# A change to a kernel

A Trainium2 kernel in raw Bass. Each change is traced through the code before it is run; then its result is given, and at the end why.

## The inputs

From the reference program:

~~~python
kernel_name = 'mk_vit_tower_postln_d4_tok_img256_r4_822c09'
~~~

The reference program's inputs, by name, type and shape:

~~~text
x: float32 [16, 3, 96, 96]
L0_tok_W: float32 [64, 768]
L0_tok_b: float32 [64]
L0_attn_ln_w: float32 [64]
L0_attn_ln_b: float32 [64]
L0_attn_Wu: float32 [64, 128]
L0_attn_bu: float32 [128]
L0_attn_Wv: float32 [64, 128]
L0_attn_bv: float32 [128]
L0_attn_Wbase: float32 [64, 128]
L0_attn_bbase: float32 [128]
L0_attn_q_w: float32 [1, 128]
L0_attn_q_b: float32 [1, 128]
L0_attn_k_w: float32 [1, 128]
L0_attn_k_b: float32 [1, 128]
L0_attn_w_rel: float32 [2047]
L0_attn_Wo: float32 [128, 64]
L0_attn_bo: float32 [64]
L0_ffn_gate_w: float32 [64, 8]
L0_ffn_gate_b: float32 [8]
L0_ffn_w1: float32 [8, 64, 256]
L0_ffn_b1: float32 [8, 256]
L0_ffn_w2: float32 [8, 256, 64]
L0_ffn_b2: float32 [8, 64]
L1_attn_nu_log: float32 [64]
L1_attn_theta_log: float32 [64]
L1_attn_gamma_log: float32 [64]
L1_attn_B_re: float32 [64, 64]
L1_attn_B_im: float32 [64, 64]
L1_attn_C_re: float32 [64, 64]
L1_attn_C_im: float32 [64, 64]
L1_ffn_router_w: float32 [8, 64]
L1_ffn_w1: float32 [8, 64, 64]
L1_ffn_b1: float32 [8, 64]
L1_ffn_w2: float32 [8, 64, 64]
L1_ffn_b2: float32 [8, 64]
L2_attn_Wq: float32 [64, 64]
L2_attn_Wk: float32 [64, 64]
L2_attn_Wv: float32 [64, 64]
L2_attn_Wo: float32 [64, 64]
L2_ffn_gamma: float32 [64]
L2_ffn_beta: float32 [64]
L2_ffn_Wr: float32 [64, 8]
L2_ffn_br: float32 [8]
L2_ffn_W1: float32 [8, 64, 128]
L2_ffn_b1: float32 [8, 128]
L2_ffn_W2: float32 [8, 128, 64]
L2_ffn_b2: float32 [8, 64]
L3_attn_W: float32 [64, 64]
L3_ffn_W1: float32 [64, 256]
L3_ffn_b1: float32 [256]
L3_ffn_Wg: float32 [256, 8]
L3_ffn_bg: float32 [8]
L3_ffn_Wd: float32 [8, 256, 64]
L3_ffn_bd: float32 [8, 64]
~~~

## The kernel

This version passes the check below. Parts that the changes do not touch are left out, as marked.

~~~python
from contextlib import ExitStack
import numpy as np
import concourse.bass as bass
from concourse import mybir
ALU = mybir.AluOpType
ACT = mybir.ActivationFunctionType
AX = mybir.AxisListType.X
F32 = mybir.dt.float32
BF16 = mybir.dt.bfloat16
I32 = mybir.dt.int32
P = 128
IMAGES, SIDE, PATCH, CHANNELS = 16, 96, 16, 3
POS = (SIDE // PATCH) ** 2
TOK = IMAGES * POS
D = 64
HALF = TOK // 2
TT, NT = 96, HALF // 96
PER = IMAGES // 2
IN_K = CHANNELS * PATCH * PATCH // P
E = 8
CAP = -(-5 * TOK // (4 * E))
MPE = 1024
HEADS, DH, TOP = 4, 16, 8
SPAD = 40
QT = 5
FT = 5
NEG = -1.0e30
EPS = 1e-5
FMAX = 3.4028234e38
PI = float(np.pi)
WIDTHS = [
# ... lines 32 to 45 left out
OFF = {}
# ... lines 47 to 50 left out
WCOLS = _at
GROUPS = {"tok": ("tok_w", "gamma_log"), "a0": ("bu", "bo_row"), "f0": ("gate_w", "w1_0"), "f0b": ("w2_0", "w2_0"),
          "cen": ("lru_c1", "b2_2"), "r1": ("lru_b1", "w1_1"), "r2": ("wq2", "w1_2"), "r3": ("W3", "Wd")}
CONST_WIDTHS = [("ident", P), ("ident2", P), ("centre", P), ("mean", 2), ("rope_c", POS), ("rope_s", POS), ("sign", 1),
                ("first", E)]
COFF = {}
# ... lines 57 to 60 left out
CCOLS = _at
BCONST_WIDTHS = [("ones_tri", 2 * TT), ("ident", P), ("id2", D), ("selk", QT * P)]
BOFF = {}
_at = 0
for _name, _w in BCONST_WIDTHS:
    BOFF[_name] = (_at, _at + _w)
    _at += _w
BCOLS = _at
SEL1, SEL2 = 2 * E * P, E * P
SEMS = """tok_w const bconst sels maskk patch0 patch1 patch2 patch3 patch4 patch5
w_a0 w_f0 w_f0b w_cen w_r1 w_r2 w_r3
rows_c wo_c cen_c rows_zero still topped replaced filled idrep
acc sq xc var sd rs bc hp xn
dve_step act_step pool_step
lru_exp lru_ang lru_sin lru_tab
proj_base proj_base_sw proj_v proj_u silu_base silu_v silu_u rope_in q_ready k_ready qk_done kern_ready ctx_done uc_ready
logits exp_in exp_out onehot counted comb_split comb_turned comb_t ctf_ready gates z_done act_out gated y_done
guard_read guarded
lru_u lru_w
k_done q_done v2_done q_hi q_parts k_parts k_bounce k_bcast v2_ready score_mm score_red exp2_in exp2_out
prob2 prob2_t prob2_copied ctx2_done ctx2_ready
# ... lines 82 to 84 left out
def tower(nc, patches, weights, consts, bconsts, sels, maskk, scratch, out):
    with ExitStack() as ctx:
        def sb(name, shape, dt=F32):
            return ctx.enter_context(nc.sbuf_tensor(name, shape, dt))
        S = {n: ctx.enter_context(nc.semaphore(n)) for n in SEMS}
        X = sb("patch_sb", [P, IN_K, TOK])
        WT = sb("weights_sb", [P, WCOLS])
        CT = sb("consts_sb", [P, CCOLS])
        BT = sb("bconsts_sb", [P, BCOLS], BF16)
        SL = sb("selectors", [P, SEL1 + SEL2], BF16)
        def w(name, rows=P, r0=0):
            a, b = OFF[name]
            return WT[r0:r0 + rows, a:b]
        def c(name, rows=P, r0=0):
            a, b = COFF[name]
            return CT[r0:r0 + rows, a:b]
        def cb(name, rows=P, r0=0):
            a, b = BOFF[name]
            return BT[r0:r0 + rows, a:b]
        HP = sb("h", [P, HALF])
        XN = sb("xn", [P, HALF])
        XC = sb("centred", [P, HALF])
        SQ = sb("squares", [P, HALF])
        SD = sb("std", [P, 4 * NT])
        RS = sb("rstd", [TT, 4 * NT])
        eps = sb("eps", [P, 2])
        ones = sb("ones", [1, HALF])
        csum = sb("row_sums", [P, 32])
        U, B1, B2 = (sb(n, [P, TOK]) for n in ("u_sb", "base_sb", "base_sw_sb"))
        V = sb("v_sb", [P, 8, P])
        QP, QS, KP, KS = (sb(n, [P, TOK]) for n in ("qp", "qs", "kp", "ks"))
        QF, KF = sb("q_rot", [P, TOK]), sb("k_rot", [P, TOK])
        ST, KT = sb("s_biased", [P, 8, POS]), sb("kernel_T", [P, 8, POS])
        UC = sb("u_ctx", [P, TOK])
        lg = sb("logits_sb", [P, 2 * NT, E])
        ex = sb("exp_sb", [P, 2 * NT, E])
        t8 = [sb(f"gate_tmp{i}", [P, 2 * NT, E]) for i in range(4)]
# ... lines 122 to 126 left out
        CTF = sb("combine_parts_T32", [P, HALF])
        idle_in = sb("idle_operand", [P, 512], BF16)
        RING, GRING = 8, 4
        HR = sb("hidden", [P, RING, 2, HALF])
        HG = sb("hidden_gated", [P, GRING, 2, HALF])
        RY = sb("guard_y", [P, HALF])
# ... lines 133 to 142 left out
        WC, WS = sb("lru_wc", [P, TOK]), sb("lru_ws", [P, TOK])
        QA = sb("q_parts12", [P, QT * P], BF16)
        QB = sb("q_part3_sel", [P, QT * P], BF16)
        q2b = sb("q2_tmp", [D, QT * P], BF16)
        qres = sb("q_rest", [P, QT * P])
        KB = sb("k_parts_img", [P, POS * D], BF16)
        k1f = sb("k_rest", [TT, NT * P])
        kp3 = sb("k_parts_tok", [TT, 3, NT * P], BF16)
        SC = sb("scores", [P, QT, HEADS, SPAD])
        REP = sb("scores_rest", [P, QT, HEADS, SPAD])
        PR = sb("probs", [P, QT, HEADS, 64])
        top = sb("top8", [P, QT, HEADS, 8])
        d20 = [sb(f"row_stat{i}", [P, QT * HEADS]) for i in range(2)]
        PT = sb("probs_T", [P, 2, QT * P])
        VB = sb("v_blockdiag", [P, 2, IMAGES, 2 * DH])
        CX = sb("ctx2_sb", [P, HALF])
        XT = sb("x3_T", [P, HALF])
# ... lines 160 to 162 left out
        ET = sb("probs3_T", [POS, 8, P])
        HB = sb("h_by_image", [POS, PER, P])
        HH = HR[:, 0:2, :, :].rearrange("p c h n -> p c (h n)")
        G3 = sb("gates3_T", [E, FT, P])
        YM = X[:, :, :].rearrange("p k t -> p (k t)")[:, 0:FT * E * D].rearrange("p (i e d) -> p i e d", e=E, d=D)
        YR = sb("y3_sum", [P, FT, D])
        R = sb("residual", [P, FT, D])
        stat = sb("ln_stat_sb", [P, FT, 6])
        mv = sb("ln_mean_var", [P, FT, 2])
        O = sb("out_sb", [P, FT, D])
        warm = sb("table_warm", [1, 32])
        PS = ctx.enter_context(nc.psum_tensor("ps", [P, 8, 512], F32))
        ZA, ZB, G, YB, MB = 0, 2, 4, 6, 7
        def two(bank, rows=P, r0=0):
            return PS[r0:r0 + rows, bank:bank + 2, 0:HALF]
        def flat2(bank, n, rows=P):
            return PS[0:rows, bank:bank + 2, :].rearrange("p b f -> p (b f)")[:, 0:n]
        def halves(ap):
            return ap.rearrange("p (h n) -> p h n", h=2)
        psY = PS[:, YB, 0:HALF]
        psVar = PS[0:TT, G, 0:2 * NT]
        psBC = PS[:, G + 1, 0:HALF]
        psBC2 = PS[:, G, 0:HALF]
        psL = PS[0:TT, MB, 0:2 * NT * E].rearrange("p (i e) -> p i e", e=E)
        psN = PS[0:TT, MB, 64:64 + 2 * NT * E].rearrange("p (i e) -> p i e", e=E)
        psCT = PS[0:6 * E, MB, 128:128 + HALF // 2].bitcast(BF16)
        def cols(t):
            return slice(t * TT, (t + 1) * TT)
        def rows(h):
            return slice(h * 64, h * 64 + 64)
        def img(b):
            return (b % 2) * 64, b // 2
        FFN = {0: (2 * E, lambda ch: ch // 2), 1: (E // 2, lambda ch: ch), 2: (E, lambda ch: ch)}
        BASE = {0: 0, 1: 2 * E, 2: 2 * E + E // 2}
        GBASE = {0: 0, 1: E, 2: E + E // 2}
        CHUNKS = 2 * E + E // 2 + E
        block = ctx.enter_context(nc.Block())
        @block.sync
        def _(sp):
            def load(group, sem):
                a, b = OFF[GROUPS[group][0]][0], OFF[GROUPS[group][1]][1]
                sp.dma_start(WT[:, a:b], weights[:, a:b]).then_inc(S[sem], 16)
            load("tok", "tok_w")
            for k in range(IN_K):
                sp.dma_start(X[:, k, :], patches[k]).then_inc(S[f"patch{k}"], 16)
            sp.dma_start(CT[:, :], consts).then_inc(S["const"], 16)
            load("a0", "w_a0")
            load("cen", "w_cen")
            load("f0", "w_f0")
            sp.dma_start(BT[:, :], bconsts).then_inc(S["bconst"], 16)
            sp.wait_ge(S["rows_zero"], 3)
            sp.dma_start(SL[0:6 * E, :], sels).then_inc(S["sels"], 16)
            load("f0b", "w_f0b")
            load("r1", "w_r1")
            sp.dma_start(KB[112:120, :], maskk).then_inc(S["maskk"], 16)
            for g in ("r2", "r3"):
                load(g, "w_" + g)
            for part in range(3):
                sp.wait_ge(S["k_parts"], part + 1)
                sp.dma_start(scratch[part].rearrange("(g p) e -> p g e", p=TT),
                             kp3[:, part, :].rearrange("p (g e) -> p g e", e=D)).then_inc(S["k_bounce"], 16)
            sp.wait_ge(S["k_bounce"], 3 * 16)
            sp.dma_start(KB[64:64 + 3 * IMAGES, :],
                         scratch.rearrange("a (b n) e -> (a b) (n e)", b=IMAGES)).then_inc(S["k_bcast"], 16)
            sp.wait_ge(S["hp"], 8 + FT)
            for i in range(4):
                at = (i // 2) * HALF + (i % 2) * P
                sp.dma_start(out[at:at + P, :], O[:, i, :]).then_inc(S["stored"], 16)
            for h in range(2):
                sp.dma_start(out[h * HALF + 2 * P:(h + 1) * HALF, :], O[32 * h:32 * h + 32, 4, :]).then_inc(S["stored"], 16)
            sp.wait_ge(S["stored"], 6 * 16)
        @block.gpsimd
        def _(pool):
            steps = [0]
            def link(ins):
                steps[0] += 1
                ins.then_inc(S["pool_step"], 1)
                pool.wait_ge(S["pool_step"], steps[0])
            def gates32(n):
                pool.wait_ge(S["comb_t"], n + 1)
                pool.tensor_copy(CTF[0:6 * E, :], CT3[0:6 * E, :]).then_inc(S["ctf_ready"], 1)
            fills = [(eps[:, 0:1], EPS), (eps[:, 1:2], EPS * EPS), (ones[:, :], 1.0), (SC[:, :, :, :], NEG), (PR[:, :, :, SPAD:64], 0.0), (VB[:, :, :, :], 0.0),
                     (warm[:, :], 0.0), (rr[:, :], 1.0),
                     (mv[:, :, :], 1.0)]
            for n, (t, value) in enumerate(fills):
                pool.memset(t, value).then_inc(S["filled"], 1)
            pool.wait_ge(S["filled"], len(fills))
            pool.wait_ge(S["lru_exp"], 2)
            link(pool.tensor_scalar(par[:, 4:5], par[:, 2:3], 1.0 / (2 * PI), None, ALU.mult))
            link(pool.tensor_copy(kint[:, :], par[:, 4:5]))
            link(pool.tensor_copy(par[:, 7:8], kint[:, :]))
            hi = float(np.float32(6.28125))
            link(pool.tensor_scalar(par[:, 4:5], par[:, 7:8], -hi, par[:, 2:3], ALU.mult, ALU.add))
            link(pool.tensor_scalar(par[:, 4:5], par[:, 7:8], -(2 * PI - hi), par[:, 4:5], ALU.mult, ALU.add))
            pool.tensor_scalar(par[:, 4:5], par[:, 4:5], 3.1415925, -3.1415925, ALU.min, ALU.max)\
                .then_inc(S["lru_ang"], 1)
            link(pool.memset(ck[:, 0:1], 1.0))
            link(pool.memset(sk[:, 0:1], 0.0))
            link(pool.memset(rr[:, 0:TOK:POS], 0.0))
            pool.wait_ge(S["bconst"], 16)
            pool.tensor_copy(KB[0:64, :].rearrange("p (s e) -> p s e", s=POS),
                             cb("id2", 64).unsqueeze(1).to_broadcast([64, POS, D])).then_inc(S["idrep"], 1)
            pool.wait_ge(S["idrep"], 1)
            pool.tensor_copy(QB[64:120, :], cb("selk", 56, 64)).then_inc(S["idrep"], 1)
            pool.wait_ge(S["idrep"], 2)
            gates32(0)
            pool.wait_ge(S["lru_sin"], 2)
            link(pool.tensor_scalar(rr[:, :], rr[:, :], par[:, 1:2], None, ALU.mult))
            link(pool.tensor_copy(sk[:, 1:2], par[:, 5:6]))
            link(pool.tensor_scalar(tt1[:, 0:1], par[:, 6:7], par[:, 6:7], -2.0, ALU.mult, ALU.mult))
            link(pool.tensor_scalar(ck[:, 1:2], tt1[:, 0:1], 1.0, None, ALU.add))
            known = 1
            while known < POS - 1:
                n = min(known, POS - 1 - known)
                cz, sz = ck[:, known:known + 1], sk[:, known:known + 1]
                cj, sj = ck[:, 1:n + 1], sk[:, 1:n + 1]
                new = slice(known + 1, known + n + 1)
                link(pool.tensor_scalar(tt1[:, 0:n], sj, sz, None, ALU.mult))
                link(pool.tensor_scalar(tt2[:, 0:n], sj, cz, None, ALU.mult))
                link(pool.tensor_scalar(ck[:, new], cj, cz, None, ALU.mult))
                link(pool.tensor_scalar(sk[:, new], cj, sz, None, ALU.mult))
                link(pool.tensor_tensor(ck[:, new], ck[:, new], tt1[:, 0:n], ALU.subtract))
                link(pool.tensor_tensor(sk[:, new], sk[:, new], tt2[:, 0:n], ALU.add))
                known += n
            pool.tensor_scalar(Cin[:, :], ck[:, :], par[:, 3:4], None, ALU.mult).then_inc(S["lru_tab"], 1)
            pool.tensor_scalar(Sin[:, :], sk[:, :], par[:, 3:4], c("sign"), ALU.mult, ALU.mult).then_inc(S["lru_tab"], 1)
            pool.tensor_scalar(Cout[:, :], ck[:, :], c("sign"), None, ALU.mult).then_inc(S["lru_tab"], 1)
            pool.tensor_scalar(Sout[:, :], sk[:, :], -1.0, None, ALU.mult).then_inc(S["lru_tab"], 1)
            gates32(1)
            gates32(2)
        @block.tensor
        def _(pe):
            mm = pe.matmul
            def idle(n, bank):
                for _ in range(n):
                    mm(PS[:, bank, :], idle_in[:, 0:P], idle_in[:, :], start=True, stop=True)
            def variance(k):
                idle(1, ZA)
                pe.wait_ge(S["sq"], k + 1)
                for t in range(NT):
                    last = mm(psVar[:, 2 * t:2 * t + 2], SQ[:, cols(t)], c("mean"), start=True, stop=True)
                last.then_inc(S["var"], 1)
            def broadcast(dst, at):
                for t in range(NT):
                    for h in range(2):
                        last = mm(dst[rows(h), cols(t)], RS[:, at + 2 * t + h:at + 2 * t + h + 1].to_broadcast([TT, D]),
                                  c("ident", TT)[:, 0:TT], start=True, stop=True)
                last.then_inc(S["bc"], 1)
            def spread(k):
                idle(2, ZA)
                pe.wait_ge(S["rs"], k + 1)
                broadcast(psBC, 0)
                idle(2, ZA)
            def residual(name, stop=False):
                mm(psY, c(name), HP[:, :], start=True, stop=stop, skip_group_check=True)
            def logits(n, src, weight):
                for t in range(NT):
                    last = mm(PS[0:TT, MB, 2 * E * t:2 * E * (t + 1)], src[:, cols(t)], w(weight), start=True, stop=True)
                last.then_inc(S["logits"], 1)
            def ffn(n, src):
                chunks, gate_of = FFN[n]
                w1 = w(f"w1_{n}").rearrange("p (c f) -> p c f", f=P)
                w2 = w(f"w2_{n}").rearrange("p (c d) -> p c d", d=D)
                sel = (SL[:, 0:SEL1] if n != 1 else SL[:, SEL1:SEL1 + SEL2]).rearrange("p (g h f) -> p g h f", h=2, f=P)
                def up(ch):
                    z = ZA if ch % 2 == 0 else ZB
                    if ch >= 2:
                        pe.wait_ge(S["act_out"], BASE[n] + ch - 1)
                    for h in range(2):
                        last = mm(PS[:, z + h, 0:HALF], w1[rows(h), ch, :], src[rows(h), :], start=True, stop=True)
                    last.then_inc(S["z_done"], 1)
                def gate(g, before):
                    for h in range(2):
                        if before > 0:
                            pe.wait_ge(S["gated"], 2 * (BASE[n] + before - 1) + h + 1)
                        mm(PS[:, G + h, 0:HALF], sel[:, g, h, :], CT3[:, :], start=True, stop=True)\
                            .then_inc(S["gates"], 1)
                def down(ch):
                    pe.wait_ge(S["gated"], 2 * (BASE[n] + ch) + 2)
                    for h in range(2):
                        last = mm(PS[rows(h), YB, 0:HALF], w2[:, ch, :], HG[:, ch % GRING, h, :],
                                  start=False, stop=(ch == chunks - 1), skip_group_check=True)
                    last.then_inc(S["y_done"], 1)
# ... lines 346 to 348 left out
                if n == 0:
# ... lines 350 to 353 left out
                    for k in range(2 * NT - 1):
                        later = 2 * NT - 1 - k
                        last = mm(psN[:, k + 1:2 * NT, :], tri[:, 0, :],
                                  ohb[:, k, :].unsqueeze(1).to_broadcast([TT, later, E]),
                                  start=False, stop=(later == 1), skip_group_check=True)
                    last.then_inc(S["counted"], 1)
                for ch in range(early[0], early[1]):
                    up(ch)
                idle(2, G)
                pe.wait_ge(S["comb_split"], n + 1)
                for t in range(NT):
                    last = pe.transpose(psCT[:, cols(t)], comb3[:, 2 * t:2 * t + 2, :].rearrange("p i e -> p (i e)"),
                                        cb("ident", TT)[:, 0:TT])
                last.then_inc(S["comb_turned"], 1)
                if n == 1:
                    residual("ident2")
                if n == 2:
                    residual("ident")
                pe.wait_ge(S["comb_t"], n + 1)
                pe.wait_ge(S["sels"], 16)
                for ch in range(chunks):
                    if ch == 0 or gate_of(ch) != gate_of(ch - 1):
                        gate(gate_of(ch), ch)
                    if ch == 0:
                        pe.wait_ge(S["ctf_ready"], n + 1)
                        mm(psY, w(f"b2_{n}"), CTF[:, :], start=(n == 0), stop=False, skip_group_check=True)
                    if ch > 0:
                        down(ch - 1)
                    if early[1] + ch < chunks:
                        up(early[1] + ch)
                down(chunks - 1)
            pe.wait_ge(S["still"], 1)
            pe.wait_ge(S["rows_c"], 2)
            pe.wait_ge(S["filled"], 3)
            mm(psY, w("tok_b_row", 1), ones[0:1, :], start=True, stop=False, skip_group_check=True)
            tokw = w("tok_w").rearrange("p (k d) -> p k d", k=IN_K)
            for k in range(IN_K):
                pe.wait_ge(S[f"patch{k}"], 16)
                for h in range(2):
                    last = mm(PS[rows(h), YB, 0:HALF], tokw[:, k, :], X[:, k, h * HALF:(h + 1) * HALF],
                              start=False, stop=(k == IN_K - 1), skip_group_check=True)
            last.then_inc(S["acc"], 1)
            for j in range(2):
# ... lines 397 to 435 left out
            pe.wait_ge(S["silu_u"], 1)
            pe.wait_ge(S["wo_c"], 1)
            pe.wait_ge(S["hp"], 1)
            residual("ident")
            mm(psY, w("bo_row", 1), ones[0:1, :], start=False, stop=False, skip_group_check=True)
            pe.wait_ge(S["uc_ready"], 1)
            for h in range(2):
                last = mm(PS[rows(h), YB, 0:HALF], w("Wo"), UC[:, h * HALF:(h + 1) * HALF],
                          start=False, stop=True, skip_group_check=True)
            last.then_inc(S["acc"], 1)
            variance(1)
            pe.wait_ge(S["xc"], 2)
            pe.wait_ge(S["w_f0"], 16)
            logits(0, XC, "gate_w")
            spread(1)
            pe.wait_ge(S["w_f0b"], 16)
            pe.wait_ge(S["hp"], 2)
            ffn(0, HP)
            pe.wait_ge(S["guard_read"], 1)
            residual("ident")
            pe.wait_ge(S["guarded"], 1)
            mm(psY, c("centre"), RY[:, :], start=False, stop=True, skip_group_check=True).then_inc(S["acc"], 1)
            variance(2)
            spread(2)
            pe.wait_ge(S["w_r1"], 16)
            pe.wait_ge(S["hp"], 3)
            for bank, name in ((ZA, "lru_b1"), (ZB, "lru_b2")):
                for h in range(2):
                    last = mm(PS[:, bank + h, 0:HALF], w(name)[rows(h), :], HP[rows(h), :], start=True, stop=True)
                last.then_inc(S["lru_u"], 1)
            pe.wait_ge(S["cen_c"], 1)
            residual("ident")
            idle(9, MB)
            for which, (name, src) in enumerate((("lru_c1", WC), ("lru_c2", WS))):
                pe.wait_ge(S["lru_w"], which + 1)
                for h in range(2):
                    last = mm(PS[rows(h), YB, 0:HALF], w(name), src[:, h * HALF:(h + 1) * HALF],
                              start=False, stop=(which == 1), skip_group_check=True)
            last.then_inc(S["acc"], 1)
            variance(3)
            pe.wait_ge(S["xc"], 4)
            logits(1, XC, "router_w")
            spread(3)
            pe.wait_ge(S["hp"], 4)
            ffn(1, HP)
            variance(4)
            spread(4)
            pe.wait_ge(S["w_r2"], 16)
            pe.wait_ge(S["hp"], 5)
            for t in range(NT):
                last = mm(PS[0:TT, ZA, t * P:(t + 1) * P], HP[:, cols(t)], w("wk"), start=True, stop=True)
            last.then_inc(S["k_done"], 1)
            for h in range(2):
                last = mm(PS[:, ZB + h, 0:HALF], w("wq2")[rows(h), :],
                          HP[rows(h), :].rearrange("p (b n) -> p n b", n=POS), start=True, stop=True)
            last.then_inc(S["q_done"], 1)
            for b8 in range(PER):
                for hp in range(2):
                    for h in range(2):
                        last = mm(PS[hp * 64:hp * 64 + POS, G + h, b8 * 32:(b8 + 1) * 32],
                                  HP[rows(h), b8 * POS:(b8 + 1) * POS],
                                  w("wv2")[rows(h), hp * 32:(hp + 1) * 32], start=True, stop=True)
            last.then_inc(S["v2_done"], 1)
            residual("ident")
            idle(8, MB)
            pe.wait_ge(S["q_parts"], 3)
            idle(4, MB)
            pe.wait_ge(S["idrep"], 2)
            pe.wait_ge(S["maskk"], 16)
            pe.wait_ge(S["k_bcast"], 16)
            n = 0
            for j in range(QT):
                for g in range(j + 1):
                    keys = min(8, POS - 8 * g)
                    if n >= 4:
                        pe.wait_ge(S["score_red"], n - 3)
                    k2 = 120 if g == j else 112
                    mm(PS[:, n % 4, 0:keys * D].rearrange("p (s e) -> p s e", e=D), QA[:, j * P:(j + 1) * P],
                       cb("id2").unsqueeze(1).to_broadcast([P, keys, D]), start=True, stop=False)
                    mm(PS[:, n % 4, 0:keys * D], QB[0:k2, j * P:(j + 1) * P],
                       KB[0:k2, g * 8 * D:(g * 8 + keys) * D], start=False, stop=True).then_inc(S["score_mm"], 1)
                    n += 1
            pe.wait_ge(S["score_red"], n)
            idle(7, MB)
            pe.wait_ge(S["topped"], QT * HEADS)
            idle(7, MB)
            pe.wait_ge(S["replaced"], QT * HEADS)
            idle(7, MB)
            pe.wait_ge(S["exp2_in"], 1)
# ... lines 525 to 536 left out
            for b8 in range(PER):
                for pair in range(2):
                    for h in range(2):
                        src = PT[:, pair, :].rearrange("p (j h n b) -> p h b j n", j=QT, h=2, b=8)
                        last = mm(PS[h * 64 + pair * 32:h * 64 + pair * 32 + 32, MB, b8 * SPAD:(b8 + 1) * SPAD]
                                  .rearrange("p (j n) -> p j n", j=QT),
                                  VB[:, pair, h * PER + b8, :], src[:, h, b8], start=True, stop=True)
            last.then_inc(S["ctx2_done"], 1)
            idle(2, ZA)
            pe.wait_ge(S["ctx2_ready"], 1)
            mm(psY, w("wo2"), CX[:, :], start=False, stop=True, skip_group_check=True).then_inc(S["acc"], 1)
            variance(5)
            pe.wait_ge(S["rs"], 6)
            broadcast(psBC2, 2 * NT)
            spread(5)
            pe.wait_ge(S["xn"], 2)
            logits(2, XN, "Wr")
            pe.wait_ge(S["hp"], 6)
            ffn(2, XN)
            variance(6)
            spread(6)
            pe.wait_ge(S["w_r3"], 16)
            pe.wait_ge(S["hp"], 7)
            mm(PS[:, ZB, 0:HALF], w("W3"), HP[:, :], start=True, stop=True).then_inc(S["x3_done"], 1)
            for b8 in range(PER):
                last = pe.transpose(PS[0:POS, G + b8 // 4, (b8 % 4) * P:(b8 % 4 + 1) * P],
                                    HP[:, b8 * POS:(b8 + 1) * POS], c("ident"))
            last.then_inc(S["h3_t"], 1)
            residual("ident")
            pe.wait_ge(S["x3_ready"], 1)
            for b8 in range(PER):
# ... lines 568 to 589 left out
            spread(7)
            pe.wait_ge(S["hp"], 8)
            w13 = w("w1_3").rearrange("p (c f) -> p c f", c=2)
            for ch in range(2):
# ... lines 594 to 597 left out
            def tok3(i, ch):
                return HH[:, ch, i * P:min(TOK, (i + 1) * P)]
            def n3(i):
                return P if i < 4 else 64
# ... lines 602 to 609 left out
            for i in range(FT):
                for ch in range(2):
                    last = mm(PS[0:n3(i), MB, i * E:(i + 1) * E], tok3(i, ch), w("Wg")[:, ch * E:(ch + 1) * E],
                              start=(ch == 0), stop=(ch == 1))
            last.then_inc(S["logits"], 1)
            wd = w("Wd").rearrange("p (c f) -> p c f", c=2)
            for i in range(FT):
# ... lines 617 to 632 left out
        def _(act):
            steps = [0]
            def link(ins):
                steps[0] += 1
                ins.then_inc(S["act_step"], 1)
                act.wait_ge(S["act_step"], steps[0])
            def square(k, sem, count):
                act.wait_ge(S[sem], count)
                act.activation(SQ[:, :], psY, ACT.Square).then_inc(S["sq"], 1)
                act.wait_ge(S["var"], k + 1)
                if k == 5:
                    act.activation(SD[0:TT, 2 * NT:4 * NT], psVar, ACT.Sqrt, bias=eps[0:TT, 1:2], scale=1.0 + EPS)\
                       .then_inc(S["sd"], 1)
                act.activation(SD[0:TT, 0:2 * NT], psVar, ACT.Sqrt, bias=eps[0:TT, 0:1]).then_inc(S["sd"], 1)
            tables = [0]
            def table(func):
                tables[0] += 1
                act.activation(warm[:, tables[0]:tables[0] + 1], warm[:, 0:1], func)
            def hidden(n, func, chunk):
                for ch in chunk:
                    at = BASE[n] + ch
                    act.wait_ge(S["z_done"], at + 1)
                    if at >= RING:
                        act.wait_ge(S["gated"], 2 * (at - RING) + 2)
                    act.activation(HR[:, at % RING, :, :], two(ZA if ch % 2 == 0 else ZB), func,
                                   bias=w(f"b1_{n}")[:, ch:ch + 1]).then_inc(S["act_out"], 1)
# ... lines 659 to 665 left out
            act.activation(par[:, 6:7], par[:, 4:5], ACT.Sin, scale=0.5).then_inc(S["lru_sin"], 1)
            act.wait_ge(S["filled"], 9)
            table(ACT.Sqrt)
            square(0, "acc", 1)
            table(ACT.Silu)
            act.wait_ge(S["w_a0"], 16)
            act.wait_ge(S["proj_base"], 1)
            act.activation(halves(B1[:, :]), two(ZA), ACT.Silu, bias=w("bbase")).then_inc(S["silu_base"], 1)
            act.wait_ge(S["proj_base_sw"], 1)
            act.activation(halves(B2[:, :]), two(G), ACT.Silu, bias=w("bbase_sw")).then_inc(S["silu_base"], 1)
# ... lines 676 to 719 left out
            table(ACT.Gelu)
            act.wait_ge(S["w_r2"], 16)
            hidden(2, ACT.Gelu, range(1))
            act.wait_ge(S["exp_in"], 3)
# ... lines 724 to 754 left out
            act.wait_ge(S["g3_turned"], 2)
            act.activation(G3[:, 4, 0:64], PS[0:E, MB, 0:64], ACT.Copy).then_inc(S["g3_ready"], 1)
            act.wait_ge(S["ln_aggr"], FT)
            act.activation(SD[:, 0:FT], mv[:, :, 1], ACT.Sqrt, bias=eps[:, 0:1]).then_inc(S["sd"], 1)
        @block.vector
        def _(dve):
            steps = [0]
            def step(ins):
                steps[0] += 1
                ins.then_inc(S["dve_step"], 1)
            def sync():
                dve.wait_ge(S["dve_step"], steps[0])
            def link(ins):
                step(ins)
                sync()
            def centre_rows(a, parts, groups, sem):
                x = WT[0:parts, a:a + groups * D].rearrange("p (g d) -> p g d", d=D)
                link(dve.tensor_reduce(csum[0:parts, 0:groups], x, AX, ALU.add))
                sums = csum[0:parts, 0:groups].unsqueeze(2).to_broadcast([parts, groups, D])
                dve.scalar_tensor_tensor(x, sums, -1.0 / D, x, ALU.mult, ALU.add).then_inc(S[sem], 1)
            def variance(k):
                dve.wait_ge(S["sq"], k + 1)
                dve.tensor_copy(XC[:, :], psY).then_inc(S["xc"], 1)
                dve.wait_ge(S["sd"], k + 1 if k < 5 else k + 2)
                n = 4 * NT if k == 5 else 2 * NT
                dve.reciprocal(RS[:, 0:n], SD[0:TT, 0:n]).then_inc(S["rs"], 1)
            def normalise(k, dst, sem):
                dve.wait_ge(S["bc"], k + 1 if k < 5 else k + 2)
                dve.tensor_tensor(dst, XC[:, :], psBC, ALU.mult).then_inc(S[sem], 1)
            def col(x, p, n):
                return x[0:p, 0:n].unsqueeze(2).to_broadcast([p, n, E])
            def t_(x, p, n):
                return x[0:p, 0:n, :]
            def top_first(dst, score, best, tmp, mxi, p, n):
                link(dve.tensor_tensor(t_(tmp, p, n), t_(score, p, n), col(best, p, n), ALU.is_equal))
                link(dve.tensor_tensor(t_(tmp, p, n), t_(tmp, p, n),
                                       c("first", p).unsqueeze(1).to_broadcast([p, n, E]), ALU.mult))
                link(dve.tensor_reduce(mxi[0:p, 0:n], t_(tmp, p, n), AX, ALU.max))
                link(dve.tensor_tensor(t_(dst, p, n), t_(tmp, p, n), col(mxi, p, n), ALU.is_equal))
            def split_gates(n):
                link(dve.tensor_copy(comb3[:, :, 0:E], comb[0:TT, :, :]))
                link(dve.tensor_tensor(t8[1][0:TT, :, :], comb[0:TT, :, :], comb3[:, :, 0:E], ALU.subtract))
                link(dve.tensor_copy(comb3[:, :, E:2 * E], t8[1][0:TT, :, :]))
                dve.tensor_tensor(comb3[:, :, 2 * E:3 * E], t8[1][0:TT, :, :], comb3[:, :, E:2 * E],
                                  ALU.subtract).then_inc(S["comb_split"], 1)
                dve.wait_ge(S["comb_turned"], n + 1)
                dve.tensor_copy(CT3[0:6 * E, :], psCT).then_inc(S["comb_t"], 1)
            def top2(n):
                p, k = TT, 2 * NT
                link(dve.tensor_reduce(m6[0][0:p, :], lg[0:p, :, :], AX, ALU.max))
                top_first(t8[2], lg, m6[0], t8[1], m6[3], p, k)
                link(dve.scalar_tensor_tensor(lg[0:p, :, :], t8[2][0:p, :, :], NEG, lg[0:p, :, :], ALU.mult, ALU.add))
                link(dve.tensor_reduce(m6[4][0:p, :], lg[0:p, :, :], AX, ALU.max))
                dve.tensor_tensor(m6[1][0:p, :], m6[4][0:p, :], m6[0][0:p, :], ALU.subtract).then_inc(S["exp_in"], 1)
                top_first(t8[3], lg, m6[4], t8[1], m6[3], p, k)
                dve.wait_ge(S["exp_out"], n + 1)
                step(dve.tensor_scalar(m6[3][0:p, :], m6[2][0:p, :], 0.5, 0.5, ALU.mult, ALU.add))
                link(dve.tensor_scalar(m6[5][0:p, :], m6[2][0:p, :], -0.5, 0.5, ALU.mult, ALU.add))
                step(dve.tensor_tensor(t8[3][0:p, :, :], t8[3][0:p, :, :], col(m6[3], p, k), ALU.mult))
                link(dve.tensor_tensor(t8[2][0:p, :, :], t8[2][0:p, :, :], col(m6[5], p, k), ALU.mult))
                link(dve.tensor_tensor(comb[0:p, :, :], t8[2][0:p, :, :], t8[3][0:p, :, :], ALU.add))
                split_gates(n)
            def gate_hidden(n):
                chunks, gate_of = FFN[n]
                for ch in range(chunks):
                    at = BASE[n] + ch
                    dve.wait_ge(S["act_out"], at + 1)
                    if at >= GRING:
                        dve.wait_ge(S["y_done"], at - GRING + 1)
                    for h in range(2):
                        dve.wait_ge(S["gates"], 2 * (GBASE[n] + gate_of(ch)) + h + 1)
                        dve.tensor_tensor(HG[:, at % GRING, h, :], HR[:, at % RING, h, :], PS[:, G + h, 0:HALF], ALU.mult)\
                           .then_inc(S["gated"], 1)
            dve.memset(idle_in[:, :], 0.0).then_inc(S["still"], 1)
            dve.memset(SL[:, :], 0.0).then_inc(S["rows_zero"], 1)
            dve.memset(CT3[:, :], 0.0).then_inc(S["rows_zero"], 1)
            dve.memset(CTF[:, :], 0.0).then_inc(S["rows_zero"], 1)
            dve.wait_ge(S["tok_w"], 16)
            centre_rows(OFF["tok_w"][0], P, IN_K, "rows_c")
            dve.wait_ge(S["rows_c"], 1)
            centre_rows(OFF["tok_b_row"][0], 1, 2, "rows_c")
            variance(0)
            dve.wait_ge(S["xc"], 1)
            step(dve.tensor_copy(HP[:, :], XC[:, :]))
            normalise(0, QF[:, 0:HALF], "hp")
            dve.wait_ge(S["hp"], 1)
            dve.tensor_scalar(XN[:, :], QF[:, 0:HALF], w("ln_w"), w("ln_b"), ALU.mult, ALU.add).then_inc(S["xn"], 1)
            dve.wait_ge(S["w_a0"], 16)
            centre_rows(OFF["Wo"][0], P, 1, "dve_step")
            steps[0] += 1
            sync()
            centre_rows(OFF["bo_row"][0], 1, 2, "wo_c")
            dve.wait_ge(S["wo_c"], 1)
            dve.wait_ge(S["w_cen"], 16)
            centre_rows(OFF["lru_c1"][0], P, (OFF["b2_2"][1] - OFF["lru_c1"][0]) // D, "cen_c")
            tab_c = c("rope_c").unsqueeze(1).to_broadcast([P, IMAGES, POS])
            tab_s = c("rope_s").unsqueeze(1).to_broadcast([P, IMAGES, POS])
            def imgs(x):
                return x[:, :].rearrange("p (b n) -> p b n", b=IMAGES)
            def parity(x):
                return x[:, :].rearrange("p (q a n) -> p a q n", a=2, n=POS)
# ... lines 856 to 858 left out
            link(dve.tensor_tensor(imgs(QS), imgs(QS), tab_s, ALU.mult))
            dve.tensor_tensor(QF[:, :], QP[:, :], QS[:, :], ALU.add).then_inc(S["q_ready"], 1)
            dve.wait_ge(S["rope_in"], 3)
            step(dve.tensor_tensor(imgs(KP), imgs(KP), tab_c, ALU.mult))
            dve.wait_ge(S["rope_in"], 4)
            link(dve.tensor_tensor(imgs(KS), imgs(KS), tab_s, ALU.mult))
            dve.tensor_tensor(KF[:, :], KP[:, :], KS[:, :], ALU.add).then_inc(S["k_ready"], 1)
            dve.wait_ge(S["qk_done"], 1)
            s8 = PS[:, ZA, 0:8 * POS].rearrange("p (q m) -> p q m", q=8)
# ... lines 868 to 875 left out
            def router(n, scaled):
                p, k = TT, 2 * NT
                dve.wait_ge(S["logits"], n + 1)
                if scaled is not None:
                    dve.wait_ge(S["rs"], scaled + 1)
                    link(dve.tensor_tensor(lg[0:p, :, :], psL, col(RS, p, k), ALU.mult))
                if n == 0:
                    link(dve.tensor_tensor(lg[0:p, :, :], lg[0:p, :, :],
                                           w("gb0", p).unsqueeze(1).to_broadcast([p, k, E]), ALU.add))
                if n == 2:
                    link(dve.tensor_tensor(lg[0:p, :, :], psL,
                                           w("br", p).unsqueeze(1).to_broadcast([p, k, E]), ALU.add))
            def in_order(x):
                return x.rearrange("p (h t) e -> p h t e", h=2)
            def by_tile(x):
                return x.rearrange("p (t h) e -> p h t e", h=2)
            variance(1)
            router(0, 1)
            link(dve.tensor_reduce(m6[0][0:TT, :], lg[0:TT, :, :], AX, ALU.max))
            dve.tensor_tensor(t8[0][0:TT, :, :], lg[0:TT, :, :], col(m6[0], TT, 2 * NT), ALU.subtract)\
               .then_inc(S["exp_in"], 1)
            normalise(1, HP[:, :], "hp")
            top_first(t8[2], lg, m6[0], t8[1], m6[1], TT, 2 * NT)
            dve.tensor_copy(in_order(ohb[:, :, :]), by_tile(t8[2][0:TT, :, :])).then_inc(S["onehot"], 1)
            dve.wait_ge(S["exp_out"], 1)
            link(dve.tensor_reduce(m6[2][0:TT, :], ex[0:TT, :, :], AX, ALU.add))
            link(dve.reciprocal(m6[3][0:TT, :], m6[2][0:TT, :]))
            link(dve.tensor_tensor(comb[0:TT, :, :], t8[2][0:TT, :, :], col(m6[3], TT, 2 * NT), ALU.mult))
# ... lines 904 to 908 left out
            dve.wait_ge(S["y_done"], 2 * E)
            dve.tensor_copy(RY[:, :], psY).then_inc(S["guard_read"], 1)
            dve.wait_ge(S["guard_read"], 1)
            step(dve.tensor_scalar(np_[:, :], RY[:, :], FMAX, 1.0e4, ALU.is_gt, ALU.mult))
# ... lines 913 to 920 left out
            def by_image(ap):
                return ap[:, :].rearrange("p (h b n) -> p h b n", h=2, b=8)
            def over_images(tab):
                return tab[:, :].unsqueeze(1).unsqueeze(1).to_broadcast([P, 2, 8, POS])
# ... lines 925 to 933 left out
            router(1, 3)
            normalise(3, HP[:, :], "hp")
            top2(1)
            gate_hidden(1)
            variance(4)
            normalise(4, HP[:, :], "hp")
            dve.wait_ge(S["k_done"], 1)
            psK = PS[0:TT, ZA, 0:NT * P].rearrange("p (t h e) -> p h t e", t=NT, h=2)
            def by_half(x):
                return x.rearrange("p (h t e) -> p h t e", h=2, t=NT)
            dve.tensor_copy(by_half(kp3[:, 0, :]), psK).then_inc(S["k_parts"], 1)
            dve.wait_ge(S["k_parts"], 1)
            link(dve.tensor_tensor(by_half(k1f[:, :]), psK, by_half(kp3[:, 0, :]), ALU.subtract))
            dve.tensor_copy(kp3[:, 1, :], k1f[:, :]).then_inc(S["k_parts"], 1)
            dve.wait_ge(S["k_parts"], 2)
            dve.tensor_tensor(kp3[:, 2, :], k1f[:, :], kp3[:, 1, :], ALU.subtract).then_inc(S["k_parts"], 1)
            def slots(x, r0=0, n=P):
                return x[r0:r0 + n, :].rearrange("p (j h r) -> p h j r", j=QT, h=2)
            dve.wait_ge(S["q_done"], 1)
            psQ = PS[:, ZB:ZB + 2, 0:320].rearrange("p h (j r) -> p h j r", j=QT)
            dve.tensor_copy(slots(QA), psQ).then_inc(S["q_hi"], 1)
            dve.wait_ge(S["q_hi"], 1)
            link(dve.tensor_tensor(slots(qres), psQ, slots(QA), ALU.subtract))
            dve.tensor_copy(QA[64:128, :], qres[64:128, :]).then_inc(S["q_parts"], 1)
            dve.wait_ge(S["q_parts"], 1)
            dve.tensor_copy(q2b[:, :], qres[0:64, :]).then_inc(S["q_parts"], 1)
            dve.wait_ge(S["q_parts"], 2)
            dve.tensor_tensor(QB[0:64, :], qres[0:64, :], q2b[:, :], ALU.subtract).then_inc(S["q_parts"], 1)
            n = 0
            for j in range(QT):
                for g in range(j + 1):
                    keys = min(8, POS - 8 * g)
                    dve.wait_ge(S["score_mm"], n + 1)
                    dve.tensor_reduce(SC[:, j, :, 8 * g:8 * g + keys].rearrange("p h s -> p s h"),
                                      PS[:, n % 4, 0:keys * D].rearrange("p (s h d) -> p s h d", h=HEADS, d=DH),
                                      AX, ALU.max).then_inc(S["score_red"], 1)
                    n += 1
            dve.wait_ge(S["score_red"], n)
            for j in range(QT):
                for h in range(HEADS):
                    dve.max(top[:, j, h, :], SC[:, j, h, :]).then_inc(S["topped"], 1)
            dve.wait_ge(S["topped"], QT * HEADS)
            for j in range(QT):
                for h in range(HEADS):
                    dve.match_replace(REP[:, j, h, :], top[:, j, h, :], SC[:, j, h, :], 3 * NEG)\
                        .then_inc(S["replaced"], 1)
            dve.wait_ge(S["replaced"], QT * HEADS)
            sc20 = SC[:, :, :, :].rearrange("p j h s -> p (j h) s")
            rep20 = REP[:, :, :, :].rearrange("p j h s -> p (j h) s")
            pr20 = PR[:, :, :, 0:SPAD].rearrange("p j h s -> p (j h) s")
            def row20(x):
                return x.unsqueeze(2).to_broadcast([P, QT * HEADS, SPAD])
# ... lines 986 to 989 left out
            link(dve.tensor_tensor(pr20, sc20, rep20, ALU.mult))
            link(dve.tensor_reduce(d20[0][:, :], pr20, AX, ALU.add))
            link(dve.reciprocal(d20[1][:, :], d20[0][:, :]))
            dve.tensor_tensor(pr20, pr20, row20(d20[1][:, :]), ALU.mult).then_inc(S["prob2"], 1)
            dve.wait_ge(S["prob2_t"], 1)
            dve.tensor_copy(PT[:, 0, :], flat2(ZA, QT * P)).then_inc(S["prob2_copied"], 1)
            variance(5)
            dve.wait_ge(S["bc"], 6)
            link(dve.tensor_tensor(XN[:, :], XC[:, :], psBC2, ALU.mult))
            dve.tensor_scalar(XN[:, :], XN[:, :], w("gam2"), w("bet2"), ALU.mult, ALU.add).then_inc(S["xn"], 1)
            normalise(5, HP[:, :], "hp")
            router(2, None)
            top2(2)
            gate_hidden(2)
            variance(6)
            normalise(6, HP[:, :], "hp")
            dve.wait_ge(S["s3_done"], 1)
            s3 = PS[:, ZA:ZA + 2, 0:4 * POS].rearrange("p h (q m) -> p h q m", q=4)
            def row3(x):
                return x[:, :].rearrange("p (h q) -> p h q", h=2).unsqueeze(3).to_broadcast([P, 2, 4, POS])
            def by3(x):
                return x[:, :, :].rearrange("p (h q) m -> p h q m", h=2)
# ... lines 1012 to 1018 left out
            normalise(7, HP[:, :], "hp")
            dve.wait_ge(S["logits"], 4)
            psL3 = PS[:, MB, 0:FT * E].rearrange("p (i e) -> p i e", e=E)
            link(dve.tensor_tensor(lg[:, 0:FT, :], psL3, w("bg").unsqueeze(1).to_broadcast([P, FT, E]), ALU.add))
            link(dve.tensor_reduce(m6[0][:, 0:FT], lg[:, 0:FT, :], AX, ALU.max))
            dve.tensor_tensor(t8[0][:, 0:FT, :], lg[:, 0:FT, :], col(m6[0], P, FT), ALU.subtract).then_inc(S["exp_in"], 1)
            top_first(t8[2], lg, m6[0], t8[1], m6[1], P, FT)
            dve.wait_ge(S["exp_out"], 4)
# ... lines 1027 to 1050 left out
            for i in range(FT):
                p = P if i < 4 else 64
                dve.tensor_scalar(O[0:p, i, :], R[0:p, i, :], mv[0:p, i, 0:1], m6[5][0:p, i:i + 1],
                                  ALU.subtract, ALU.mult).then_inc(S["hp"], 1)
def _constants():
    cst = np.zeros((P, CCOLS), np.float32)
    bcs = np.zeros((P, BCOLS), np.float32)
    def put(dst, off, name, a, r0=0):
        s, e = off[name]
        dst[r0:r0 + a.shape[0], s:e] = a.reshape(a.shape[0], -1)
# ... lines 1061 to 1071 left out
    put(cst, COFF, "first", np.tile(E - np.arange(E), (P, 1)))
# ... lines 1073 to 1078 left out
    put(bcs, BOFF, "selk", np.tile((np.arange(IMAGES)[:, None] == image) & real, (3, 1)).astype(np.float32), 64)
# ... lines 1080 to 1091 left out
def _pack(i):
    pk = np.zeros((P, WCOLS), np.float32)
    def put(name, a, r0=0):
        s, e = OFF[name]
        pk[r0:r0 + a.shape[0], s:e] = a.reshape(a.shape[0], -1)
    def col(name, a):
        put(name, a.reshape(-1, 1))
    def both(name, a):
        put(name, a)
        put(name, a, 64)
    def diag(name, a):
        r, n = a.shape
        s, e = OFF[name]
        pk[0:r, s:s + n] = a
        pk[r:2 * r, s + n:e] = a
    def over(name, a):
        put(name, np.tile(a.reshape(1, -1), (P, 1)))
    def swap(a):
        return np.concatenate([a[..., 64:], a[..., :64]], -1)
    put("tok_w", i["L0_tok_W"].T.reshape(IN_K, P, D).transpose(1, 0, 2))
    put("tok_b_row", np.tile(i["L0_tok_b"], 2).reshape(1, -1))
# ... lines 1113 to 1131 left out
    put("bo_row", np.tile(i["L0_attn_bo"], 2).reshape(1, -1))
    def parts(name, b2):
        diag(name, np.tile(b2, (3, 1)))
# ... lines 1135 to 1148 left out
    br, bi = i["L1_attn_B_re"].T, i["L1_attn_B_im"].T
# ... lines 1150 to 1171 left out
def kernel(**inputs):
# ... lines 1173 to 1187 left out
    args = [nc.dram_tensor(n, a.shape, mybir.dt.from_np(a.dtype), kind="ExternalInput").ap()
            for n, a in arrays.items()]
    scratch = nc.dram_tensor("k_scratch", (3, TOK, D), BF16, kind="Internal").ap()
    out = nc.dram_tensor("out_0", (TOK, D), F32, kind="ExternalOutput").ap()
# ... lines 1192 to 1195 left out
~~~

## The check

Each version is built for the chip and then run in the instruction-level simulator with its race detector on. The run must end, and the outputs must be finite and agree with the reference within bounds. A version can fail by a data race, a semaphore race, a deadlock, NaN or inf, wrong values, a read of memory that it has not written, or a refusal by the build. The simulator fills memory that was never written with NaN and refuses most reads of bytes that still belong to an earlier tile.

## Change 1, to the kernel above

~~~diff
--- before.py
+++ after.py
@@ -69,7 +69,7 @@
 SEL1, SEL2 = 2 * E * P, E * P
 SEMS = """tok_w const bconst sels maskk patch0 patch1 patch2 patch3 patch4 patch5
 w_a0 w_f0 w_f0b w_cen w_r1 w_r2 w_r3
-rows_c wo_c cen_c rows_zero still topped replaced filled idrep
+rows_c wo_c cen_c wr_gam wr_bet_mm wr_bet rows_zero still topped replaced filled idrep
 acc sq xc var sd rs bc hp xn
 dve_step act_step pool_step
 lru_exp lru_ang lru_sin lru_tab
@@ -106,6 +106,7 @@
         XC = sb("centred", [P, HALF])
         SQ = sb("squares", [P, HALF])
         SD = sb("std", [P, 4 * NT])
+        WRG, BRC = sb("router2_gamma", [P, 2 * E]), sb("router2_bias", [TT, E])
         RS = sb("rstd", [TT, 4 * NT])
         eps = sb("eps", [P, 2])
         ones = sb("ones", [1, HALF])
@@ -289,6 +290,8 @@
             pool.tensor_scalar(Cout[:, :], ck[:, :], c("sign"), None, ALU.mult).then_inc(S["lru_tab"], 1)
             pool.tensor_scalar(Sout[:, :], sk[:, :], -1.0, None, ALU.mult).then_inc(S["lru_tab"], 1)
             gates32(1)
+            pool.wait_ge(S["w_r2"], 16)
+            pool.tensor_scalar(WRG[:, :], w("Wr"), w("gam2"), None, ALU.mult).then_inc(S["wr_gam"], 1)
             gates32(2)
         @block.tensor
         def _(pe):
@@ -317,7 +320,7 @@
                 mm(psY, c(name), HP[:, :], start=True, stop=stop, skip_group_check=True)
             def logits(n, src, weight):
                 for t in range(NT):
-                    last = mm(PS[0:TT, MB, 2 * E * t:2 * E * (t + 1)], src[:, cols(t)], w(weight), start=True, stop=True)
+                    last = mm(PS[0:TT, MB, 2 * E * t:2 * E * (t + 1)], src[:, cols(t)], weight, start=True, stop=True)
                 last.then_inc(S["logits"], 1)
             def ffn(n, src):
                 chunks, gate_of = FFN[n]
@@ -367,8 +370,6 @@
                 last.then_inc(S["comb_turned"], 1)
                 if n == 1:
                     residual("ident2")
-                if n == 2:
-                    residual("ident")
                 pe.wait_ge(S["comb_t"], n + 1)
                 pe.wait_ge(S["sels"], 16)
                 for ch in range(chunks):
@@ -376,7 +377,10 @@
                         gate(gate_of(ch), ch)
                     if ch == 0:
                         pe.wait_ge(S["ctf_ready"], n + 1)
-                        mm(psY, w(f"b2_{n}"), CTF[:, :], start=(n == 0), stop=False, skip_group_check=True)
+                        mm(psY, w(f"b2_{n}"), CTF[:, :], start=(n != 1), stop=False, skip_group_check=True)
+                    if n == 2 and ch == 2:
+                        pe.wait_ge(S["hp"], 6)
+                        mm(psY, c("ident"), HP[:, :], start=False, stop=False, skip_group_check=True)
                     if ch > 0:
                         down(ch - 1)
                     if early[1] + ch < chunks:
@@ -446,7 +450,7 @@
             variance(1)
             pe.wait_ge(S["xc"], 2)
             pe.wait_ge(S["w_f0"], 16)
-            logits(0, XC, "gate_w")
+            logits(0, XC, w("gate_w"))
             spread(1)
             pe.wait_ge(S["w_f0b"], 16)
             pe.wait_ge(S["hp"], 2)
@@ -474,7 +478,7 @@
             last.then_inc(S["acc"], 1)
             variance(3)
             pe.wait_ge(S["xc"], 4)
-            logits(1, XC, "router_w")
+            logits(1, XC, w("router_w"))
             spread(3)
             pe.wait_ge(S["hp"], 4)
             ffn(1, HP)
@@ -497,8 +501,11 @@
                                   w("wv2")[rows(h), hp * 32:(hp + 1) * 32], start=True, stop=True)
             last.then_inc(S["v2_done"], 1)
             residual("ident")
-            idle(8, MB)
+            mm(PS[0:TT, MB, 0:E], w("bet2", 64).to_broadcast([64, TT]), w("Wr", 64)[:, 0:E], start=True, stop=True)\
+                .then_inc(S["wr_bet_mm"], 1)
+            idle(8, ZA)
             pe.wait_ge(S["q_parts"], 3)
+            pe.wait_ge(S["wr_bet"], 1)
             idle(4, MB)
             pe.wait_ge(S["idrep"], 2)
             pe.wait_ge(S["maskk"], 16)
@@ -546,12 +553,15 @@
             pe.wait_ge(S["ctx2_ready"], 1)
             mm(psY, w("wo2"), CX[:, :], start=False, stop=True, skip_group_check=True).then_inc(S["acc"], 1)
             variance(5)
+            pe.wait_ge(S["wr_gam"], 1)
+            pe.wait_ge(S["xc"], 6)
+            logits(2, XC, WRG[:, :])
+            idle(1, ZA)
             pe.wait_ge(S["rs"], 6)
             broadcast(psBC2, 2 * NT)
-            spread(5)
+            broadcast(psBC, 0)
+            idle(2, ZA)
             pe.wait_ge(S["xn"], 2)
-            logits(2, XN, "Wr")
-            pe.wait_ge(S["hp"], 6)
             ffn(2, XN)
             variance(6)
             spread(6)
@@ -797,6 +807,8 @@
                 link(dve.tensor_copy(comb3[:, :, E:2 * E], t8[1][0:TT, :, :]))
                 dve.tensor_tensor(comb3[:, :, 2 * E:3 * E], t8[1][0:TT, :, :], comb3[:, :, E:2 * E],
                                   ALU.subtract).then_inc(S["comb_split"], 1)
+                if n == 2:
+                    normalise(5, HP[:, :], "hp")
                 dve.wait_ge(S["comb_turned"], n + 1)
                 dve.tensor_copy(CT3[0:6 * E, :], psCT).then_inc(S["comb_t"], 1)
             def top2(n):
@@ -883,8 +895,10 @@
                     link(dve.tensor_tensor(lg[0:p, :, :], lg[0:p, :, :],
                                            w("gb0", p).unsqueeze(1).to_broadcast([p, k, E]), ALU.add))
                 if n == 2:
-                    link(dve.tensor_tensor(lg[0:p, :, :], psL,
-                                           w("br", p).unsqueeze(1).to_broadcast([p, k, E]), ALU.add))
+                    link(dve.tensor_tensor(lg[0:p, :, :], psL, RS[:, 2 * NT:4 * NT].unsqueeze(2).to_broadcast([p, k, E]),
+                                           ALU.mult))
+                    link(dve.tensor_tensor(lg[0:p, :, :], lg[0:p, :, :],
+                                           BRC[:, :].unsqueeze(1).to_broadcast([p, k, E]), ALU.add))
             def in_order(x):
                 return x.rearrange("p (h t) e -> p h t e", h=2)
             def by_tile(x):
@@ -947,6 +961,8 @@
             dve.tensor_copy(kp3[:, 1, :], k1f[:, :]).then_inc(S["k_parts"], 1)
             dve.wait_ge(S["k_parts"], 2)
             dve.tensor_tensor(kp3[:, 2, :], k1f[:, :], kp3[:, 1, :], ALU.subtract).then_inc(S["k_parts"], 1)
+            dve.wait_ge(S["wr_bet_mm"], 1)
+            dve.tensor_tensor(BRC[:, :], PS[0:TT, MB, 0:E], w("br", TT), ALU.add).then_inc(S["wr_bet"], 1)
             def slots(x, r0=0, n=P):
                 return x[r0:r0 + n, :].rearrange("p (j h r) -> p h j r", j=QT, h=2)
             dve.wait_ge(S["q_done"], 1)
@@ -997,7 +1013,6 @@
             dve.wait_ge(S["bc"], 6)
             link(dve.tensor_tensor(XN[:, :], XC[:, :], psBC2, ALU.mult))
             dve.tensor_scalar(XN[:, :], XN[:, :], w("gam2"), w("bet2"), ALU.mult, ALU.add).then_inc(S["xn"], 1)
-            normalise(5, HP[:, :], "hp")
             router(2, None)
             top2(2)
             gate_hidden(2)
~~~

### Trace

1. Hunks in order.
- SEMS gains `wr_gam`, `wr_bet_mm`, `wr_bet`.
- New SBUF `WRG` [128, 16] F32 and `BRC` [96, 8] F32.
- Pool: after `gates32(1)`, a wait on `w_r2`, then `WRG = Wr * gam2`, inc `wr_gam`.
- PE `logits` takes an AP; the calls for 0 and 1 are adapted.
- `ffn(2)`: the early `residual("ident")` goes; b2 now starts psY for n = 2; an ident matmul follows at ch == 2 after `hp` >= 6.
- PE k/q/v phase: one matmul into bank MB (7), inc `wr_bet_mm`; `idle(8, MB)` becomes `idle(8, ZA)`; a wait on `wr_bet` precedes `idle(4, MB)`.
- PE after `variance(5)`: logits from XC and WRG, then the two broadcasts; the old `spread(5)`, the logits on XN and the `hp` 6 wait go.
- DVE: `normalise(5)` moves into `split_gates` at n == 2; router 2 scales by RS columns 6.. and adds BRC; BRC is written after `k_parts`.

2. Constants. SIDE//PATCH = 6, POS = 36, TOK = 576, HALF = 288, TT = 96, NT = 3. RS has 12 columns, 2*NT = 6. Banks: ZA 0-1, ZB 2-3, G 4-5, YB 6, MB 7. psVar is in bank 4, psBC in bank 5, psBC2 in bank 4. The SBUF growth is 64 + 32 bytes per partition; the total cannot be formed from the printed lines.

3. WRG on Pool: `w("Wr")` is [128, 16], since logits emits 2E columns; `w("gam2")` is a per-partition scalar, used that way by DVE already. Is `w_r2` the right group? r2 runs from "wq2" to "w1_2". OFF's order is left out, so the place of Wr, gam2, bet2 and br is unseen; the old code waited only for `w_r2` and `w_r3` in this region, and `w_r3` comes after ffn(2), so these names must lie in r2 or earlier. The PE waits `w_r2` before the k matmuls. DVE reads gam2 with no own wait, downstream of PE. Operands are SBUF, legal for Pool.

4. Does Pool reach it without a cycle? `gates32(1)` waits `comb_t` >= 2, from DVE split_gates(1). Then the `w_r2` load, free of Pool. Then gates32(2). PE's `wr_gam` wait is after ffn(1), so it is met.

5. The bet matmul: `mm(PS[0:TT, MB, 0:E], w("bet2", 64).to_broadcast([64, TT]), w("Wr", 64)[:, 0:E], ...)`. The stationary operand is [64, 96] with zero step, the moving one [64, 8]; out [96, 8]. A broadcast stationary operand already occurs in `broadcast`. Result is sum over d of bet2[d]*Wr[d, e]. Wr is block diagonal for the two halves (a `diag` helper exists), so rows 0-63 with columns 0..7 are the weights. That packing is left out, but logits multiplies [128, 96] features by [128, 16] to give two halves.

6. Who else uses bank 7 then? Previous writers: ffn(1)'s logits, psCT transpose. DVE read psCT before `comb_t` 2, long before. PE's residual precedes. The bank-7 matmul follows `variance(4)` and `spread(4)`. After it, `idle(8, ZA)` writes bank 0 and, if idle writes one bank only, `PS[:, 0, :]`, all 512 columns.

7. Bank 0 is where `k_done`'s k projections lie: `mm(PS[0:TT, ZA, t * P:(t + 1) * P], ...)`, three tiles of 128 columns, 96 partitions. DVE reads them as `psK = PS[0:TT, ZA, 0:NT * P]` in `tensor_copy(by_half(kp3[:, 0, :]), psK)` and again in the `k1f` subtract. In the passing code the idles went to MB, so bank 0 stayed intact until `q_parts` 3. After the change PE issues `idle(8, ZA)` directly after the bet matmul. Is there a PE wait between `k_done` and that idle?

8. PE's sequence from `k_done`: 3 k matmuls, 2 q matmuls (N = 288), 8*2*2 = 32 v matmuls, `residual("ident")`, the bet matmul, then `idle(8, ZA)`. Printed waits in between: none. The first wait after is `pe.wait_ge(S["q_parts"], 3)`, after the idles. So nothing on PE orders the idle's write of bank 0 after DVE's two psK reads.

9. Could DVE's reads be ordered otherwise? DVE waits `k_done` >= 1, copies, incs `k_parts`, waits, subtracts with psK. These orders are on DVE only; `k_parts` is waited by sp, not by PE. `wr_bet_mm` goes from PE to DVE, the wrong direction. So the idle write and the psK reads are unordered.

10. Does time separate them? DVE's copy is 384 elements from PSUM, about (120 + 384)/0.96 = 525 ns, plus a semaphore trip; the subtract another. PE's 32 small matmuls at about 25 ns floor, some 800 ns, plus q at 120-240 ns each and one residual. The idle starts at perhaps 1.3 us after `k_done`; the DVE copy then the subtract end at about 1.1-1.3 us. Even if timing spares the data, a race detector looks for an order, and there is none. If timing does not spare it, the zeros of `idle_in` replace k in the subtract and bank 0 collides.

11. Is the idle itself a write that a detector counts? It is an ordinary matmul with start=True into `PS[:, bank, :]`. Other idles into ZA need checking by the same standard: `variance(k)` does `idle(1, ZA)` before waiting `sq`, e.g. `variance(5)` after `ctx2_done`; PT's copy from ZA (`prob2_copied`) precedes. `spread` idles ZA when the act reads of ZA are finished through `act_out`. Those readers have finished through waits. Here the reader is live.

12. Remaining places. BRC: DVE waits `wr_bet_mm`, reads bank 7 and `w("br", TT)`, one PSUM input; PE's `idle(4, MB)` waits `wr_bet`. DVE's `wr_bet` occurs before the q part, and PE waits `q_parts` 3 first, so no cycle. BRC is [96, 8], read much later by router 2; its DVE write is finished through PE's `wr_bet` wait and the later chain.

13. Logits 2: PE waits `wr_gam`, `xc` 6, then writes bank 7 columns 0..47. Prior bank-7 reader: CX from ctx2, ordered through `ctx2_ready`. psVar in bank 4: `broadcast(psBC2)` writes bank 4 after `rs` >= 6, hence after `sd`, after both act reads of psVar. The `idle(1, ZA)` adds no reader.

14. Router 2: `dve.wait_ge(S["logits"], 3)`, then multiplies psL by RS columns 6..11, which are rstd of the second normalisation, and adds BRC. XN = XC*r*gam2 + bet2, so logits are r*(XC·WRG) + bet2·Wr + br, correct. RS was written by DVE's reciprocal; PE waited `rs`, and DVE waits `bc` 6 from it.

15. Moved normalise(5): it waits `bc` >= 7 and reads bank 5 (psBC). ffn(2)'s first gate writes banks 4-5 only after PE waits `comb_t` 3, which follows normalise in DVE order; but `idle(2, G)` inside ffn writes bank 4 (`G`) only. DVE's psBC2 read is before `xn` 2, which PE waits for. The write of bank 5 by gate follows `comb_t`'s increment, later on DVE's in-order queue. PE's `hp` 6 wait at ch == 2 is met, since normalise precedes `comb_t`. psY start at b2: DVE/ACT readers of psY ended at `xc` 6 and `sq` 6.

16. Weighing. Certain fault: the bank-0 idle matmuls have no ordering after DVE's psK reads, whatever the schedule. It comes before any wrong value could reach the output, which makes a race the first report; wrong values are the second possibility. The rest closes. The forecast is a data race on PSUM bank 0 between `idle(8, ZA)` and the psK reads.

Verdict before the run: it fails with a data race (chance of passing: 5 in 100).

### Result

The version failed with a data race.

~~~text
PsumBankConflict: PSUM bank conflict (core 0): PE WRITE(ps) and the earlier DVE READ(ps) both use PSUM bank 0, partitions 0-31, and nothing orders them: the earlier instruction is DVE instruction #136 and engine PE is only synchronized with DVE instructions through #134.
Prior Instruction I-1587 : DVE TensorTensor wait:S[k_parts]>=1 out=[dt.float32@k_rest_set:[[384, 96], [1, 384]]] in=[dt.float32@ps_set:[[4096, 96], [64, 2], [128, 3], [1, 64]], dt.bfloat16@k_parts_tok_set:[[1152, 96], [1, 384]]] op=AluOpType.subtract  update:S[dve_step]++1
Current Instruction I-678 :  PE Matmult out=[dt.float32@ps_set:[[4096, 128], [1, 512]]] in=[dt.bfloat16@idle_operand_set:[[512, 128], [1, 512]], dt.bfloat16@idle_operand_set:[[512, 128], [1, 128]]] start_tensor_calc=True stop_tensor_calc=True tile_size=(128, 128) tile_position=(0, 0) 
~~~

## Trying a fix

Steps 7 to 9 found it. The message's PE write I-678 is an `idle(8, ZA)` matmul of 512 columns into bank 0; the DVE read I-1587, instruction #136, is the `k1f` subtract of `psK`. PE is synchronized with DVE only through #134. The idles need a bank with no live reader.

~~~diff
--- before.py
+++ after.py
@@ -504,5 +504,5 @@
             mm(PS[0:TT, MB, 0:E], w("bet2", 64).to_broadcast([64, TT]), w("Wr", 64)[:, 0:E], start=True, stop=True)\
                 .then_inc(S["wr_bet_mm"], 1)
-            idle(8, ZA)
+            idle(8, ZA + 1)
             pe.wait_ge(S["q_parts"], 3)
             pe.wait_ge(S["wr_bet"], 1)
~~~

Bank 1 holds no k, q, v, psY or bet result; its last printed readers, the `ffn(1)` activations, precede PE's waits on `gated`, and the scores restart it later. The bet result in bank 7 stays untouched until `wr_bet`. No count, semaphore or allocation changes. The risks are a left-out reader of bank 1 and a later fault in the reordered router or `normalise(5)`, which the first race hid. The printed orders there close, so a pass is likely. Chance of passing: 90 in 100.

The patched version passed the check.

The run confirms that the conflict on bank 0 is gone and that no second fault stood behind it; the patched version was not run on a chip. The patch cures the fault: the eight idles now write bank 1, which holds no live data, and no wait is added. It gives up nothing of the change. Another place to mend is the order on PE: `idle(8, ZA)` could stand after `pe.wait_ge(S["q_parts"], 3)`, at the price that these eight filler matmuls no longer run before that wait.

## Why change 1 failed

The deciding rule is that two engines' accesses to one PSUM bank and quadrant need an order between them. The simulator's bank-conflict report applies it. The Trainium skill's page on PSUM says that a simultaneous PE write and DVE read there raises `PSUM_COLLISION` and mostly gives wrong reads. A chip is exposed whenever they overlap, and an early idle also writes zeros from `idle_in` over `k`.

In the passing kernel these idles went to bank 7, and the later score matmuls into bank 0 stood behind `q_parts` >= 3, which DVE raises after its `psK` reads.

The trace in hindsight. The forecast was right. Steps 7 to 9 decided it: live `psK` in bank 0, no PE wait before `idle(8, ZA)`, and `wr_bet_mm` pointing the wrong way. The message names only the subtract. By the code the first copy is unordered too, since PE's last earlier wait on DVE is `hp` >= 5, before both reads.

Step 11 is false where it says "`spread` idles ZA when the act reads of ZA are finished through `act_out`": `spread(1)` precedes `ffn(0)`, so `act_out` is still 0 there and another wait must order it.

Step 10's durations are a guess; no timing was run. Step 3 infers the weight group from the unseen `OFF` order, step 5 guesses the packing, and step 11's `prob2_copied` order rests on left-out PE lines. The patched version, which keeps the `WRG`, `BRC` and logits changes, supports the closures of steps 3, 5, 12, 13, 14 and 15.

To carry over. When a PE write, filler included, moves to another PSUM bank, list the other engines' reads and writes of each bank and quadrant it touches. Find an order, direct or through a chain of waits, between the PE write and each of them, and see that it overwrites nothing that is still to be read.
